# A change to a kernel

A Trainium2 kernel in raw Bass. Each change is traced through the code before it is run; then its result is given, and at the end why.

## The inputs

From the reference program:

~~~python
kernel_name = 'mk_conv_seq_d1_conv_nchw256_db4037'
_drawn_inputs = setup_inputs
def setup_inputs(seed: int = 0):
    np.random.seed(seed)
    _w = jnp.asarray
    def _rec_inputs():
        import jax
        import jax.numpy as jnp
        _gk = jax.random.key(seed)
        x = -7.109e-05 + 0.9999 * jax.random.normal(jax.random.fold_in(_gk, 1), (16, 256, 128, 128), jnp.float32)
        return x
    x = _rec_inputs()
    def _L0_conv_setup():
        import jax, jax.numpy as jnp
        import numpy as np
        EPS = 1e-12
        NUM_CLASSES = 80
        def _l2_normalize(x, axis):
            n = jnp.sqrt(jnp.sum(x * x, axis=axis, keepdims=True))
            return x / jnp.maximum(n, EPS)
        key = jax.random.key(seed)
        k1, k2, k3, k4 = jax.random.split(key, 4)
        B, C, H, W = (16, 256, 128, 128)
        N = NUM_CLASSES
        features = jax.random.normal(k1, (B, C, H, W), dtype=jnp.float32)
        centroids = jax.random.normal(k2, (N, C), dtype=jnp.float32)
        fc_w = jax.random.normal(k3, (C, C, 1, 1), dtype=jnp.float32) * 0.02
        fc_b = jax.random.normal(k4, (C,), dtype=jnp.float32) * 0.01
        return {'features': features, 'centroids': centroids, 'fc_w': fc_w, 'fc_b': fc_b}
    _L0_conv_all = _L0_conv_setup()
    _L0_conv_in = {k: v for k, v in _L0_conv_all.items() if k in ('centroids', 'fc_w', 'fc_b', )}
    del _L0_conv_all
    return {
        "x": x,
        "L0_conv_centroids": _L0_conv_in["centroids"],
        "L0_conv_fc_w": _L0_conv_in["fc_w"],
        "L0_conv_fc_b": _L0_conv_in["fc_b"],
    }
def setup_inputs(seed=0):
    import zlib
    import numpy as np
    out = dict(_drawn_inputs(seed))
    spreads = {}
    factors = {}
    for name, (base, spread) in spreads.items():
        noise = np.random.default_rng([zlib.crc32(name.encode()), seed]).standard_normal(out[name].shape)
        drawn = base * np.exp(spread * noise) if base else spread * noise
        out[name] = jnp.asarray(drawn.astype(out[name].dtype))
    for name, factor in factors.items():
        out[name] = (out[name] * factor).astype(out[name].dtype)
    return out
~~~

## The kernel

This version passes the check below.

~~~python
from contextlib import ExitStack
import concourse.bass as bass
from concourse import mybir
FP32 = mybir.dt.float32
FP32R = mybir.dt.float32r
BF16 = mybir.dt.bfloat16
I32 = mybir.dt.int32
U32 = mybir.dt.uint32
ALU = mybir.AluOpType
ACT = mybir.ActivationFunctionType
AX_X = mybir.AxisListType.X
EPS = 1e-12
def centre_smoothing_conv_kernel(nc, x, centroids, fc_w, fc_b, out):
    B, C, H, W = x.shape
    N = centroids.shape[0]
    O = fc_w.shape[0]
    P = 128
    KC = C // P
    OC = O // P
    PIX = 512
    T = PIX // P
    BLOCKS = H * W // PIX
    U = 4
    GROUPS = BLOCKS // U
    CX = C + 2
    TOTAL = B * BLOCKS
    GATHER = BLOCKS
    BLEND = BLOCKS + 2
    CONV = BLOCKS + 3
    STORE = BLOCKS + 4
    RING = BLOCKS + 4
    RING_GROUPS = RING // U
    x_v = x.rearrange("b (k p) h w -> b p k (h w)", p=P)
    out_v = out.rearrange("b (k p) h w -> b p k (h w)", p=P)
    table = nc.dram_tensor("centre_table", [N, C], FP32, kind="Internal").ap()
    ctx = ExitStack()
    with ctx:
        def sb(name, shape, dt=FP32):
            return ctx.enter_context(nc.sbuf_tensor(name, shape, dt))
        def pb(name, shape, dt=FP32):
            return ctx.enter_context(nc.psum_tensor(name, shape, dt))
        def sem(name):
            return ctx.enter_context(nc.semaphore(name))
        image = sb("image", [P, RING, T, C])
        index = sb("index", [P, RING, T], U32)
        stage = sb("stage", [P, 2, KC, PIX])
        x_hi = sb("x_hi", [P, T, CX], FP32R)
        x_lo = sb("x_lo", [P, T, C], FP32R)
        mask = sb("mask", [P, T, N], FP32R)
        tied = sb("tied", [P, T, N], BF16)
        rank = sb("rank", [P, T, N], BF16)
        order = sb("order", [P, T, N], BF16)
        best = sb("best", [P, T])
        best_rank = sb("best_rank", [P, T])
        rows = sb("rows", [P, U, T], U32)
        blend = sb("blend", [P, U, T, C])
        square = sb("square", [P, T, C], BF16)
        distance = sb("distance", [P, 2, T])
        alpha = sb("alpha", [P, 2, T])
        y_hi = sb("y_hi", [P, KC, PIX], FP32R)
        y_lo = sb("y_lo", [P, KC, PIX], FP32R)
        result = sb("result", [P, 2, OC, PIX])
        centre = sb("centre", [N, C])
        count = sb("count", [N, 2])
        class_t = sb("class_t", [P, KC, N])
        w_hi = sb("w_hi", [P, KC, O], FP32R)
        w_lo = sb("w_lo", [P, KC, O], FP32R)
        bias = sb("bias", [P, OC])
        ident = sb("ident", [P, P])
        norm = sb("norm", [N, 6])
        cent_in = blend[0:N, 0, 0, :]
        cent_sq = blend[0:N, 1, 0, :]
        w_in = blend[:, 2, 0:KC, :]
        order_i = blend[:, 3].rearrange("p t c -> p (t c)")[:, 0:T * N].bitcast(I32)
        xt_ps = pb("xt_ps", [P, T, C])
        yt_ps = pb("yt_ps", [P, KC, PIX])
        conv_ps = pb("conv_ps", [P, OC, PIX])
        sim_ps = pb("sim_ps", [P, T, N])
        sum_bank = pb("sum_bank", [P, PIX])
        sum_ps = sum_bank[0:N, 0:CX]
        s_const = sem("s_const")
        s_in = sem("s_in")
        s_setup_act = sem("s_setup_act")
        s_setup_dve = sem("s_setup_dve")
        s_setup_pe = sem("s_setup_pe")
        s_load = [sem(f"s_load{n}") for n in range(2)]
        s_gather = [sem(f"s_gather{n}") for n in range(U)]
        s_store = [sem(f"s_store{n}") for n in range(2)]
        s_table = sem("s_table")
        s_rows = [sem(f"s_rows{n}") for n in range(2)]
        s_sim = sem("s_sim")
        s_xt = sem("s_xt")
        s_best = sem("s_best")
        s_mask = sem("s_mask")
        s_index = sem("s_index")
        s_kept = sem("s_kept")
        s_hi = sem("s_hi")
        s_lo = sem("s_lo")
        s_sum = sem("s_sum")
        s_cchain = sem("s_cchain")
        s_centre = sem("s_centre")
        s_delta = sem("s_delta")
        s_dist = sem("s_dist")
        s_alpha = sem("s_alpha")
        s_y = sem("s_y")
        s_yt = sem("s_yt")
        s_y_hi = sem("s_y_hi")
        s_y_lo = sem("s_y_lo")
        s_conv = sem("s_conv")
        s_result = sem("s_result")
        block = ctx.enter_context(nc.Block())
        def done(n, each=1):
            return (n + 1) * each
        def landed(n):
            return (n + 1) * 16
        def behind(b, j, u, lag):
            least = lambda v, low: v if isinstance(v, int) else low
            return least(b, 2) * BLOCKS + least(j, 1) * U + u >= lag
        def live(b, j, u, lag):
            if not isinstance(b, int):
                return True
            if isinstance(j, int):
                return 0 <= b * BLOCKS + j * U + u - lag < TOTAL
            if b == 0:
                return lag < U
            return b < B or lag >= BLOCKS
        def schedule(eng, step):
            def group(b, j):
                for u in range(U):
                    step(b, j, u)
            def image_steps(b):
                group(b, 0)
                with eng.Fori(1, GROUPS) as j:
                    group(b, j)
            image_steps(0)
            image_steps(1)
            with eng.Fori(2, B) as b:
                image_steps(b)
            image_steps(B)
            group(B, GROUPS)
        def nth(b, j, u):
            return b * BLOCKS + j * U + u
        def ring_group(b, j, ahead=0):
            return (b * GROUPS + j + ahead) % RING_GROUPS
        def blend_place(b, j, u):
            return ring_group(b, j) * U + u + 2 if u < 2 else ring_group(b, j, 1) * U + u - 2
        @block.sync
        def _(sp):
            sp.dma_start(cent_in, centroids).then_inc(s_in, 16)
            sp.dma_start(w_in, fc_w.rearrange("(k p) c h w -> p k (c h w)", p=P)).then_inc(s_in, 16)
            sp.dma_start(bias[:, :], fc_b.rearrange("(k p) -> p k", p=P),
                         allow_slow_non_contiguous=True).then_inc(s_in, 16)
            def step(b, j, u):
                i = nth(b, j, u)
                if live(b, j, u, 0):
                    if behind(b, j, u, 2):
                        sp.wait_ge(s_xt, done(i - 2))
                    sp.dma_start(stage[:, u % 2], x_v[b, :, :, bass.ds((j * U + u) * PIX, PIX)]).then_inc(s_load[u % 2], 16)
                if live(b, j, u, STORE):
                    n = i - STORE
                    b2, j2 = (b - 2, GROUPS - 1) if isinstance(j, int) and j == 0 else (b - 1, j - 1)
                    sp.wait_ge(s_result, done(n, OC))
                    sp.dma_start(out_v[b2, :, :, bass.ds((j2 * U + u) * PIX, PIX)], result[:, u % 2]
                                 ).then_inc(s_store[u % 2], 16)
            schedule(sp, step)
            for slot in range(2):
                sp.wait_ge(s_store[slot], landed(TOTAL // 2 - 1))
        @block.gpsimd
        def _(pool):
            nc.gpsimd.memset(ident[:, :], 0.0).then_inc(s_const, 1)
            pool.wait_ge(s_const, 1)
            nc.gpsimd.affine_select(out=ident[:, :], in_=ident[:, :], compare_op=ALU.not_equal, fill=1.0, base=0,
                                    pattern=[[-1, P]], channel_multiplier=1).then_inc(s_const, 1)
            nc.gpsimd.iota(order_i, pattern=[[0, T], [-1, N]], base=N, channel_multiplier=0).then_inc(s_const, 1)
            pool.wait_ge(s_const, 3)
            nc.gpsimd.tensor_copy(order[:, :, :].rearrange("p t n -> p (t n)"), order_i).then_inc(s_const, 1)
            nc.gpsimd.memset(x_hi[:, :, C:CX].bitcast(FP32), 1.0).then_inc(s_const, 1)
            def step(b, j, u):
                if not live(b, j, u, GATHER):
                    return
                n = nth(b, j, u) - GATHER
                fresh = isinstance(j, int) and j == 0 and u == 0
                if behind(b, j, u, GATHER + U):
                    pool.wait_ge(s_gather[u], landed(T * (b * GROUPS + j - GROUPS) - 1))
                    pool.wait_ge(s_yt, done(n - U, KC))
                if fresh and behind(b, j, u, GATHER + 1):
                    pool.wait_ge(s_gather[U - 1], landed(T * GROUPS * (b - 1) - 1))
                pool.wait_ge(s_index, done(n))
                kept = index[:, bass.ds(ring_group(b, j, 1) * U + u, 1)].rearrange("p a t -> p (a t)")
                nc.gpsimd.tensor_copy(rows[:, u, 0:T // 2], kept[:, 0:T // 2]).then_inc(s_rows[0], 1)
                if fresh:
                    pool.wait_ge(s_const, 5)
                    pool.wait_ge(s_centre, b)
                    pool.dma_start(table, centre[:, :]).then_inc(s_table, 16)
                    pool.wait_ge(s_table, landed(b - 1))
                nc.gpsimd.tensor_copy(rows[:, u, T // 2:T], kept[:, T // 2:T]).then_inc(s_rows[1], 1)
                pool.wait_ge(s_const, 5)
                pool.wait_ge(s_rows[0], done(n))
                pool.wait_ge(s_rows[1], done(n))
                for t in range(T):
                    pool.indirect_dma_start(blend[:, u, t, :], None, table,
                                            bass.IndirectOffsetOnAxis(rows[:, u, t:t + 1], 0)
                                            ).then_inc(s_gather[u], 16)
            schedule(pool, step)
        @block.scalar
        def _(act):
            act.wait_ge(s_in, 48)
            nc.scalar.activation(cent_sq, cent_in, ACT.Square, accum_out=norm[:, 0:1]).then_inc(s_setup_act, 1)
            act.wait_ge(s_setup_act, 1)
            nc.scalar.activation(norm[:, 1:2], norm[:, 0:1], ACT.Sqrt).then_inc(s_setup_act, 1)
            nc.scalar.activation(norm[:, 4:5], norm[:, 0:1], ACT.Exp, scale=-1.0)
            for k in range(KC):
                act.wait_ge(s_setup_pe, k + 1)
                nc.scalar.activation(w_hi[:, k, :], conv_ps[:, k, 0:O], ACT.Copy).then_inc(s_setup_act, 1)
            def step(b, j, u):
                i = nth(b, j, u)
                if live(b, j, u, STORE):
                    n = i - STORE
                    if behind(b, j, u, STORE + 2):
                        act.wait_ge(s_store[u % 2], landed((b * GROUPS + j) * 2 + u // 2 - STORE // 2 - 1))
                    for o in range(OC):
                        act.wait_ge(s_conv, done(n, OC) - OC + o + 1)
                        nc.scalar.activation(result[:, u % 2, o], conv_ps[:, o], ACT.Relu,
                                             bias=bias[:, o:o + 1]).then_inc(s_result, 1)
                if live(b, j, u, CONV):
                    n = i - CONV
                    if behind(b, j, u, CONV + 1):
                        act.wait_ge(s_conv, done(n - 1, OC))
                    for k in range(KC):
                        act.wait_ge(s_yt, done(n, KC) - KC + k + 1)
                        nc.scalar.activation(y_hi[:, k], yt_ps[:, k], ACT.Copy).then_inc(s_y_hi, 1)
                if live(b, j, u, BLEND):
                    n = i - BLEND
                    act.wait_ge(s_delta, done(n))
                    for t in range(T):
                        nc.scalar.activation(square[:, t], blend[:, (u + 2) % U, t], ACT.Square,
                                             accum_out=distance[:, u % 2, t:t + 1]).then_inc(s_dist, 1)
                    act.wait_ge(s_dist, done(n, T))
                    if behind(b, j, u, BLEND + 2):
                        act.wait_ge(s_y, done(n - 2))
                    nc.scalar.activation(alpha[:, u % 2], distance[:, u % 2], ACT.Exp, scale=-1.0 / C).then_inc(s_alpha, 1)
                if live(b, j, u, 0):
                    act.wait_ge(s_xt, done(i))
                    if behind(b, j, u, RING):
                        act.wait_ge(s_y, done(i - RING))
                    nc.scalar.activation(image[:, bass.ds(ring_group(b, j) * U + u, 1)].rearrange("p a t c -> p (a t) c"),
                                         xt_ps[:, :, :], ACT.Copy).then_inc(s_kept, 1)
                    if behind(b, j, u, 1):
                        act.wait_ge(s_sum, done(i - 1))
                    nc.scalar.activation(x_hi[:, :, 0:C], xt_ps[:, :, :], ACT.Copy).then_inc(s_hi, 1)
            schedule(act, step)
        @block.vector
        def _(dve):
            squared, root, r, s = (norm[:, n:n + 1] for n in range(4))
            steps = [0]
            def then(ins):
                steps[0] += 1
                ins.then_inc(s_setup_dve, 1)
                dve.wait_ge(s_setup_dve, steps[0])
            dve.wait_ge(s_setup_act, 2)
            then(nc.vector.tensor_scalar(root, root, EPS, None, ALU.max))
            then(nc.vector.reciprocal(r, root))
            then(nc.vector.tensor_tensor(s, squared, r, ALU.mult))
            then(nc.vector.tensor_tensor(s, s, root, ALU.add))
            then(nc.vector.tensor_scalar(s, s, 0.5, EPS, ALU.mult, ALU.max))
            then(nc.vector.reciprocal(r, s))
            then(nc.vector.tensor_scalar(cent_sq, cent_in, r, None, ALU.mult))
            dve.wait_ge(s_setup_pe, KC + 1)
            then(nc.vector.tensor_copy(class_t[:, :, :], sim_ps[:, 0:KC, :]))
            for k in range(KC):
                dve.wait_ge(s_setup_act, 3 + k)
                then(nc.vector.tensor_tensor(w_lo[:, k, :], conv_ps[:, k, 0:O], w_hi[:, k, :].bitcast(FP32),
                                             ALU.subtract))
            dve.wait_ge(s_const, 5)
            def per_class(v):
                return v.unsqueeze(2).to_broadcast([P, T, N])
            def blended(b, j, u):
                return image[:, bass.ds(blend_place(b, j, u), 1)].rearrange("p a t c -> p (a t) c")
            def step(b, j, u):
                i = nth(b, j, u)
                if live(b, j, u, 1):
                    dve.wait_ge(s_hi, done(i - 1))
                    if behind(b, j, u, 2):
                        dve.wait_ge(s_sum, done(i - 2))
                    nc.vector.tensor_tensor(x_lo[:, :, :], xt_ps[:, :, :], x_hi[:, :, 0:C].bitcast(FP32),
                                            ALU.subtract).then_inc(s_lo, 1)
                if live(b, j, u, BLEND):
                    n = i - BLEND
                    slot = (u + 2) % U
                    dve.wait_ge(s_gather[slot], landed(T * ((b * GROUPS + j) - RING_GROUPS + (u + 2) // U + 1) - 1))
                    dve.wait_ge(s_kept, done(n))
                    nc.vector.tensor_tensor(blend[:, slot], blend[:, slot], blended(b, j, u), ALU.subtract).then_inc(s_delta, 1)
                if live(b, j, u, CONV):
                    n = i - CONV
                    if behind(b, j, u, CONV + 1):
                        dve.wait_ge(s_conv, done(n - 1, OC))
                    for k in range(KC):
                        dve.wait_ge(s_y_hi, done(n, KC) - KC + k + 1)
                        nc.vector.tensor_tensor(y_lo[:, k], yt_ps[:, k], y_hi[:, k].bitcast(FP32),
                                                ALU.subtract).then_inc(s_y_lo, 1)
                if isinstance(j, int) and j == 0 and u == 0 and live(b, j, u, 1):
                    dve.wait_ge(s_sum, done(i - 1))
                    nc.vector.tensor_scalar(count[:, 0:1], sum_ps[:, C:C + 1], 1.0, None, ALU.max).then_inc(s_cchain, 1)
                    dve.wait_ge(s_cchain, b * 2 - 1)
                    nc.vector.reciprocal(count[:, 1:2], count[:, 0:1]).then_inc(s_cchain, 1)
                    dve.wait_ge(s_cchain, b * 2)
                    if behind(b, j, u, BLOCKS + 1):
                        dve.wait_ge(s_table, landed(b - 2))
                    nc.vector.tensor_scalar(centre[:, :], sum_ps[:, 0:C], count[:, 1:2], None, ALU.mult).then_inc(s_centre, 1)
                if live(b, j, u, 0):
                    dve.wait_ge(s_sim, done(i))
                    nc.vector.reduce_max(best[:, :], sim_ps[:, :, :], AX_X).then_inc(s_best, 1)
                    dve.wait_ge(s_best, done(i, 4) - 3)
                    nc.vector.tensor_tensor(tied[:, :, :], sim_ps[:, :, :], per_class(best[:, :]), ALU.is_equal).then_inc(s_best, 1)
                    dve.wait_ge(s_best, done(i, 4) - 2)
                    nc.vector.tensor_tensor(rank[:, :, :], tied[:, :, :], order[:, :, :], ALU.mult).then_inc(s_best, 1)
                    dve.wait_ge(s_best, done(i, 4) - 1)
                    nc.vector.reduce_max(best_rank[:, :], rank[:, :, :], AX_X).then_inc(s_best, 1)
                    dve.wait_ge(s_best, done(i, 4))
                    if behind(b, j, u, 1):
                        dve.wait_ge(s_sum, done(i - 1))
                    nc.vector.tensor_tensor(mask[:, :, :], order[:, :, :], per_class(best_rank[:, :]), ALU.is_equal).then_inc(s_mask, 1)
                    if behind(b, j, u, RING):
                        dve.wait_ge(s_rows[1], done(i - RING))
                    nc.vector.tensor_scalar(index[:, bass.ds(ring_group(b, j) * U + u, 1)].rearrange("p a t -> p (a t)"),
                                            best_rank[:, :], -1.0, float(N), ALU.mult, ALU.add).then_inc(s_index, 1)
                if live(b, j, u, BLEND):
                    n = i - BLEND
                    slot = (u + 2) % U
                    dve.wait_ge(s_alpha, done(n))
                    place = blended(b, j, u)
                    for t in range(T):
                        last = nc.vector.scalar_tensor_tensor(blend[:, slot, t], blend[:, slot, t], alpha[:, u % 2, t:t + 1],
                                                              place[:, t], ALU.mult, ALU.add)
                    last.then_inc(s_y, 1)
            schedule(dve, step)
        @block.tensor
        def _(pe):
            pe.wait_ge(s_in, 48)
            pe.wait_ge(s_const, 5)
            for k in range(KC):
                for o in range(OC):
                    last = nc.tensor.transpose(conv_ps[:, k, o * P:(o + 1) * P], w_in[:, o, k * P:(k + 1) * P], ident[:, :])
                last.then_inc(s_setup_pe, 1)
            pe.wait_ge(s_setup_dve, 7)
            for k in range(KC):
                last = nc.tensor.transpose(sim_ps[:, k, :], cent_sq[:, k * P:(k + 1) * P], ident[0:N, 0:N])
            last.then_inc(s_setup_pe, 1)
            pe.wait_ge(s_setup_act, 4)
            pe.wait_ge(s_setup_dve, 10)
            def add_to_sums(n, first):
                pe.wait_ge(s_mask, done(n))
                pe.wait_ge(s_lo, done(n))
                for t in range(T):
                    nc.tensor.matmul(sum_ps, mask[:, t, :], x_hi[:, t, :], start=(first and t == 0), stop=False,
                                     skip_group_check=True)
                    last = nc.tensor.matmul(sum_ps[:, 0:C], mask[:, t, :], x_lo[:, t, :], start=False, stop=False,
                                            skip_group_check=True)
                last.then_inc(s_sum, 1)
            def step(b, j, u):
                i = nth(b, j, u)
                if live(b, j, u, CONV):
                    n = i - CONV
                    pe.wait_ge(s_y, done(n))
                    if behind(b, j, u, CONV + 1):
                        pe.wait_ge(s_y_lo, done(n - 1, KC))
                    for k in range(KC):
                        for t in range(T):
                            last = nc.tensor.transpose(yt_ps[:, k, t * P:(t + 1) * P], blend[:, (u + 1) % U, t, k * P:(k + 1) * P],
                                                       ident[:, :])
                        last.then_inc(s_yt, 1)
                if live(b, j, u, 0):
                    pe.wait_ge(s_load[u % 2], landed((b * GROUPS + j) * 2 + u // 2))
                    if behind(b, j, u, 1):
                        pe.wait_ge(s_best, done(i - 1, 4) - 2)
                    for t in range(T):
                        for k in range(KC):
                            last = nc.tensor.matmul(sim_ps[:, t, :], stage[:, u % 2, k, t * P:(t + 1) * P], class_t[:, k, :],
                                                    start=(k == 0), stop=(k == KC - 1))
                    last.then_inc(s_sim, 1)
                if live(b, j, u, 1):
                    first = isinstance(j, int) and j == 0 and u == 1
                    if first and behind(b, j, u, BLOCKS):
                        pe.wait_ge(s_centre, b)
                    add_to_sums(i - 1, first)
                if live(b, j, u, 0):
                    if behind(b, j, u, 1):
                        pe.wait_ge(s_lo, done(i - 1))
                    for t in range(T):
                        for k in range(KC):
                            last = nc.tensor.transpose(xt_ps[:, t, k * P:(k + 1) * P], stage[:, u % 2, k, t * P:(t + 1) * P],
                                                       ident[:, :])
                    last.then_inc(s_xt, 1)
                if live(b, j, u, CONV):
                    n = i - CONV
                    if behind(b, j, u, CONV + 1):
                        pe.wait_ge(s_result, done(n - 1, OC))
                    for k in range(KC):
                        pe.wait_ge(s_y_hi, done(n, KC) - KC + k + 1)
                        for o in range(OC):
                            for w in (w_hi, w_lo):
                                nc.tensor.matmul(conv_ps[:, o], w[:, k, o * P:(o + 1) * P], y_hi[:, k],
                                                 start=(k == 0 and w is w_hi), stop=False)
                    for k in range(KC):
                        pe.wait_ge(s_y_lo, done(n, KC) - KC + k + 1)
                        for o in range(OC):
                            last = nc.tensor.matmul(conv_ps[:, o], w_hi[:, k, o * P:(o + 1) * P], y_lo[:, k],
                                                    start=False, stop=(k == KC - 1))
                            if k == KC - 1:
                                last.then_inc(s_conv, 1)
            schedule(pe, step)
_INS = ["x", "L0_conv_centroids", "L0_conv_fc_w", "L0_conv_fc_b"]
def kernel(**inputs):
    import numpy as _np
    import concourse.bacc as _bacc
    from concourse import mybir as _mybir
    from concourse.bass_utils import run_bass_kernel_spmd as _run
    nc = _bacc.Bacc("TRN2", target_bir_lowering=False, num_devices=1)
    arrays, args = {}, []
    for name in _INS:
        a = _np.ascontiguousarray(inputs[name])
        arrays[f"in_{name}_dram"] = a
        args.append(nc.dram_tensor(f"in_{name}_dram", a.shape, _mybir.dt.from_np(a.dtype), kind="ExternalInput").ap())
    shape = inputs["x"].shape
    out_shape = (shape[0], inputs["L0_conv_fc_w"].shape[0], shape[2], shape[3])
    args.append(nc.dram_tensor("out_0_dram", out_shape, _mybir.dt.float32, kind="ExternalOutput").ap())
    centre_smoothing_conv_kernel(nc, *args)
    r = _run(nc, [arrays], core_ids=[0])
    return r.results[0]["out_0_dram"]
~~~

## The check

Each version is built for the chip and then run in the instruction-level simulator with its race detector on. The run must end, and the outputs must be finite and agree with the reference within bounds. A version can fail by a data race, a semaphore race, a deadlock, NaN or inf, wrong values, a read of memory that it has not written, or a refusal by the build. The simulator fills memory that was never written with NaN and refuses most reads of bytes that still belong to an earlier tile.

## Change 1, to the kernel above

~~~diff
--- before.py
+++ after.py
@@ -24,6 +24,7 @@
     GROUPS = BLOCKS // U
     CX = C + 2
     TOTAL = B * BLOCKS
+    ROWS = BLOCKS - 1
     GATHER = BLOCKS
     BLEND = BLOCKS + 2
     CONV = BLOCKS + 3
@@ -83,11 +84,11 @@
         s_setup_act = sem("s_setup_act")
         s_setup_dve = sem("s_setup_dve")
         s_setup_pe = sem("s_setup_pe")
-        s_load = [sem(f"s_load{n}") for n in range(2)]
+        s_load = [sem(f"s_load{n}") for n in range(U)]
         s_gather = [sem(f"s_gather{n}") for n in range(U)]
         s_store = [sem(f"s_store{n}") for n in range(2)]
         s_table = sem("s_table")
-        s_rows = [sem(f"s_rows{n}") for n in range(2)]
+        s_rows = sem("s_rows")
         s_sim = sem("s_sim")
         s_xt = sem("s_xt")
         s_best = sem("s_best")
@@ -140,10 +141,30 @@
             group(B, GROUPS)
         def nth(b, j, u):
             return b * BLOCKS + j * U + u
+        def alone(b, j, u):
+            return live(b, j, u, 0) and not live(b, j, u, CONV)
+        def first_image(b):
+            return isinstance(b, int) and b == 0
+        def stage_of(b, u):
+            if first_image(b) and u >= 2:
+                return blend[:, u].rearrange("p t c -> p (t c)").rearrange("p (k n) -> p k n", k=KC)
+            return stage[:, u % 2]
+        def xt_of(b, j, u):
+            if alone(b, j, u) and u % 2:
+                return yt_ps[:, :, :].rearrange("p k n -> p (k n)").rearrange("p (t c) -> p t c", t=T)
+            return xt_ps[:, :, :]
+        def before(b, j, u):
+            if u:
+                return b, j, u - 1
+            if isinstance(j, int) and j == 0:
+                return (b - 1 if isinstance(b, int) else b), GROUPS - 1, U - 1
+            return b, (j - 1 if isinstance(j, int) else j), U - 1
         def ring_group(b, j, ahead=0):
             return (b * GROUPS + j + ahead) % RING_GROUPS
         def blend_place(b, j, u):
             return ring_group(b, j) * U + u + 2 if u < 2 else ring_group(b, j, 1) * U + u - 2
+        def rows_place(b, j, u):
+            return ring_group(b, j, 1) * U + u + 1 if u + 1 < U else ring_group(b, j, 2) * U
         @block.sync
         def _(sp):
             sp.dma_start(cent_in, centroids).then_inc(s_in, 16)
@@ -153,9 +174,13 @@
             def step(b, j, u):
                 i = nth(b, j, u)
                 if live(b, j, u, 0):
-                    if behind(b, j, u, 2):
-                        sp.wait_ge(s_xt, done(i - 2))
-                    sp.dma_start(stage[:, u % 2], x_v[b, :, :, bass.ds((j * U + u) * PIX, PIX)]).then_inc(s_load[u % 2], 16)
+                    lag = U if first_image(b) else 2
+                    if behind(b, j, u, lag):
+                        sp.wait_ge(s_xt, done(i - lag))
+                    elif u >= 2:
+                        sp.wait_ge(s_const, 5)
+                        sp.wait_ge(s_setup_pe, KC)
+                    sp.dma_start(stage_of(b, u), x_v[b, :, :, bass.ds((j * U + u) * PIX, PIX)]).then_inc(s_load[u], 16)
                 if live(b, j, u, STORE):
                     n = i - STORE
                     b2, j2 = (b - 2, GROUPS - 1) if isinstance(j, int) and j == 0 else (b - 1, j - 1)
@@ -176,31 +201,46 @@
             nc.gpsimd.tensor_copy(order[:, :, :].rearrange("p t n -> p (t n)"), order_i).then_inc(s_const, 1)
             nc.gpsimd.memset(x_hi[:, :, C:CX].bitcast(FP32), 1.0).then_inc(s_const, 1)
             def step(b, j, u):
-                if not live(b, j, u, GATHER):
-                    return
-                n = nth(b, j, u) - GATHER
-                fresh = isinstance(j, int) and j == 0 and u == 0
-                if behind(b, j, u, GATHER + U):
-                    pool.wait_ge(s_gather[u], landed(T * (b * GROUPS + j - GROUPS) - 1))
-                    pool.wait_ge(s_yt, done(n - U, KC))
-                if fresh and behind(b, j, u, GATHER + 1):
-                    pool.wait_ge(s_gather[U - 1], landed(T * GROUPS * (b - 1) - 1))
-                pool.wait_ge(s_index, done(n))
-                kept = index[:, bass.ds(ring_group(b, j, 1) * U + u, 1)].rearrange("p a t -> p (a t)")
-                nc.gpsimd.tensor_copy(rows[:, u, 0:T // 2], kept[:, 0:T // 2]).then_inc(s_rows[0], 1)
-                if fresh:
+                i = nth(b, j, u)
+                n = i - GATHER
+                gathers = live(b, j, u, GATHER)
+                fresh = isinstance(j, int) and j == 0 and u == 0 and gathers
+                ahead = (u + 1) % U
+                if gathers:
+                    if behind(b, j, u, GATHER + 1):
+                        pool.wait_ge(s_rows, done(n, 2))
+                    if behind(b, j, u, GATHER + U):
+                        pool.wait_ge(s_yt, done(n - U, KC))
+                    elif u >= 2:
+                        pool.wait_ge(s_xt, done(BLOCKS - U + u))
+                    if fresh:
+                        if behind(b, j, u, GATHER + 1):
+                            pool.wait_ge(s_gather[U - 1], landed(T * GROUPS * (b - 1) - 1))
+                        pool.wait_ge(s_centre, b)
+                if gathers and not behind(b, j, u, GATHER + 1):
+                    pool.wait_ge(s_index, 1)
+                    nc.gpsimd.tensor_copy(rows[:, 0, :], index[:, 0, :]).then_inc(s_rows, 2)
+                    pool.wait_ge(s_rows, 2)
+                if gathers:
+                    if behind(b, j, u, ROWS + U):
+                        pool.wait_ge(s_gather[ahead], landed(T * ((b * GROUPS + j) - GROUPS + (u + 1) // U) - 1))
+                    else:
+                        pool.wait_ge(s_index, done(i - ROWS))
+                    kept = index[:, bass.ds(rows_place(b, j, u), 1)].rearrange("p a t -> p (a t)")
+                    if fresh:
+                        nc.gpsimd.tensor_copy(rows[:, ahead, 0:T // 2], kept[:, 0:T // 2]).then_inc(s_rows, 1)
+                        pool.wait_ge(s_const, 5)
+                        pool.dma_start(table, centre[:, :]).then_inc(s_table, 16)
+                        pool.wait_ge(s_table, landed(b - 1))
+                        nc.gpsimd.tensor_copy(rows[:, ahead, T // 2:T], kept[:, T // 2:T]).then_inc(s_rows, 1)
+                    else:
+                        nc.gpsimd.tensor_copy(rows[:, ahead, :], kept).then_inc(s_rows, 2)
+                if gathers:
                     pool.wait_ge(s_const, 5)
-                    pool.wait_ge(s_centre, b)
-                    pool.dma_start(table, centre[:, :]).then_inc(s_table, 16)
-                    pool.wait_ge(s_table, landed(b - 1))
-                nc.gpsimd.tensor_copy(rows[:, u, T // 2:T], kept[:, T // 2:T]).then_inc(s_rows[1], 1)
-                pool.wait_ge(s_const, 5)
-                pool.wait_ge(s_rows[0], done(n))
-                pool.wait_ge(s_rows[1], done(n))
-                for t in range(T):
-                    pool.indirect_dma_start(blend[:, u, t, :], None, table,
-                                            bass.IndirectOffsetOnAxis(rows[:, u, t:t + 1], 0)
-                                            ).then_inc(s_gather[u], 16)
+                    for t in range(T):
+                        pool.indirect_dma_start(blend[:, u, t, :], None, table,
+                                                bass.IndirectOffsetOnAxis(rows[:, u, t:t + 1], 0)
+                                                ).then_inc(s_gather[u], 16)
             schedule(pool, step)
         @block.scalar
         def _(act):
@@ -244,10 +284,10 @@
                     if behind(b, j, u, RING):
                         act.wait_ge(s_y, done(i - RING))
                     nc.scalar.activation(image[:, bass.ds(ring_group(b, j) * U + u, 1)].rearrange("p a t c -> p (a t) c"),
-                                         xt_ps[:, :, :], ACT.Copy).then_inc(s_kept, 1)
+                                         xt_of(b, j, u), ACT.Copy).then_inc(s_kept, 1)
                     if behind(b, j, u, 1):
                         act.wait_ge(s_sum, done(i - 1))
-                    nc.scalar.activation(x_hi[:, :, 0:C], xt_ps[:, :, :], ACT.Copy).then_inc(s_hi, 1)
+                    nc.scalar.activation(x_hi[:, :, 0:C], xt_of(b, j, u), ACT.Copy).then_inc(s_hi, 1)
             schedule(act, step)
         @block.vector
         def _(dve):
@@ -282,7 +322,7 @@
                     dve.wait_ge(s_hi, done(i - 1))
                     if behind(b, j, u, 2):
                         dve.wait_ge(s_sum, done(i - 2))
-                    nc.vector.tensor_tensor(x_lo[:, :, :], xt_ps[:, :, :], x_hi[:, :, 0:C].bitcast(FP32),
+                    nc.vector.tensor_tensor(x_lo[:, :, :], xt_of(*before(b, j, u)), x_hi[:, :, 0:C].bitcast(FP32),
                                             ALU.subtract).then_inc(s_lo, 1)
                 if live(b, j, u, BLEND):
                     n = i - BLEND
@@ -321,7 +361,7 @@
                         dve.wait_ge(s_sum, done(i - 1))
                     nc.vector.tensor_tensor(mask[:, :, :], order[:, :, :], per_class(best_rank[:, :]), ALU.is_equal).then_inc(s_mask, 1)
                     if behind(b, j, u, RING):
-                        dve.wait_ge(s_rows[1], done(i - RING))
+                        dve.wait_ge(s_rows, done(i - RING, 2))
                     nc.vector.tensor_scalar(index[:, bass.ds(ring_group(b, j) * U + u, 1)].rearrange("p a t -> p (a t)"),
                                             best_rank[:, :], -1.0, float(N), ALU.mult, ALU.add).then_inc(s_index, 1)
                 if live(b, j, u, BLEND):
@@ -364,18 +404,20 @@
                     pe.wait_ge(s_y, done(n))
                     if behind(b, j, u, CONV + 1):
                         pe.wait_ge(s_y_lo, done(n - 1, KC))
+                    else:
+                        pe.wait_ge(s_lo, done(i - 2))
                     for k in range(KC):
                         for t in range(T):
                             last = nc.tensor.transpose(yt_ps[:, k, t * P:(t + 1) * P], blend[:, (u + 1) % U, t, k * P:(k + 1) * P],
                                                        ident[:, :])
                         last.then_inc(s_yt, 1)
                 if live(b, j, u, 0):
-                    pe.wait_ge(s_load[u % 2], landed((b * GROUPS + j) * 2 + u // 2))
+                    pe.wait_ge(s_load[u], landed(b * GROUPS + j))
                     if behind(b, j, u, 1):
                         pe.wait_ge(s_best, done(i - 1, 4) - 2)
                     for t in range(T):
                         for k in range(KC):
-                            last = nc.tensor.matmul(sim_ps[:, t, :], stage[:, u % 2, k, t * P:(t + 1) * P], class_t[:, k, :],
+                            last = nc.tensor.matmul(sim_ps[:, t, :], stage_of(b, u)[:, k, t * P:(t + 1) * P], class_t[:, k, :],
                                                     start=(k == 0), stop=(k == KC - 1))
                     last.then_inc(s_sim, 1)
                 if live(b, j, u, 1):
@@ -384,11 +426,12 @@
                         pe.wait_ge(s_centre, b)
                     add_to_sums(i - 1, first)
                 if live(b, j, u, 0):
-                    if behind(b, j, u, 1):
-                        pe.wait_ge(s_lo, done(i - 1))
+                    lag = 2 if alone(b, j, u) else 1
+                    if behind(b, j, u, lag):
+                        pe.wait_ge(s_lo, done(i - lag))
                     for t in range(T):
                         for k in range(KC):
-                            last = nc.tensor.transpose(xt_ps[:, t, k * P:(k + 1) * P], stage[:, u % 2, k, t * P:(t + 1) * P],
+                            last = nc.tensor.transpose(xt_of(b, j, u)[:, t, k * P:(k + 1) * P], stage_of(b, u)[:, k, t * P:(t + 1) * P],
                                                        ident[:, :])
                     last.then_inc(s_xt, 1)
                 if live(b, j, u, CONV):
~~~

### Trace

1. The hunks, in order.
- `ROWS = BLOCKS - 1` = 31.
- `s_load` becomes four semaphores; `s_rows` becomes one.
- Helpers `alone`, `stage_of`, `xt_of`, `before`, `rows_place`: views of `blend`, `stage`, `yt_ps`, `xt_ps`, and an index slot.
- sync: load lag 4 in image 0, new target, new waits.
- gpsimd: rows are copied one tile ahead; `s_index` waits are mostly gone.
- scalar, vector: `xt_ps` becomes `xt_of`; the index reuse wait becomes `done(i - RING, 2)`.
- tensor: `s_lo` wait before the first `yt_ps` transposes, new `s_load` value, new operands, lag 2 or 1.

2. Constants: BLOCKS 32, GROUPS 8, T 4, KC 2, TOTAL 512, RING 36, RING_GROUPS 9, GATHER 32, BLEND 34, CONV 35, STORE 36. `alone` holds for i = 0..34: a symbolic j in image 0 gives `lag < U`, 35 < 4, false; in image 1 at j = 0, i - 35 is negative for u = 0..2. At i = 35 and for symbolic b it is false.

3. Loads. In image 0 tiles with u = 2, 3 land in `blend[:, 2]` and `blend[:, 3]`, 1024 fp32 each, viewed [P, 2, 512]: the size of a stage slot. Do they overwrite `w_in` or `order_i`? At i = 2, 3 the `elif u >= 2` branch waits `s_const` 5 (the copy out of `order_i` is increment 4) and `s_setup_pe` 2 (both groups of `w_in` transposes). Closed. `cent_in` and `cent_sq` lie in slots 0 and 1, untouched. Tile 4 waits `s_xt` done(0), the previous user of `stage[:, 0]`. At i = 32 the lag is 2: it waits tile 30, while the last user of `stage[:, 0]` was tile 28; i = 34 waits tile 32, its exact predecessor. Matmul reads precede the transposes on TensorE, whose matmuls complete in order.

4. Load counts: tensor waits `landed(b * GROUPS + j)`: i = 0 gives 16, i = 4 gives 32 on `s_load[0]`, i = 511 gives 2048 on `s_load[3]`, which is 128 loads. Could two loads on one semaphore be in flight? Tile i + 4 is issued after `s_xt` of tile i (image 0) or i + 2, and each implies the tensor engine's wait for load i. The Trainium skill's DMA page warns about exactly that sharing; here it does not arise.

5. Gather into blend slots that served as stage. At i = 34 pool waits `s_xt` done(30), at i = 35 done(31): the last tiles of blend 2 and 3. From i = 36 `s_yt` done(n - 4) applies. Slots 0 and 1 at i = 32, 33 come after `s_centre` 1, far past setup. No overlap remains.

6. Rows ahead. `rows_place` must be (i - 31) mod 36 = (i + 5) mod 36: u = 0..2 gives group + 1, place u + 1, which is i + 5; u = 3 gives group + 2, place 0, also i + 5. i = 32 copies tile 0 by `index[:, 0, :]` after `s_index` 1 and waits `s_rows` 2, then copies tile 1 in halves (`s_rows` 4). i = 33 waits done(1, 2) = 4 before gathering with `rows[:, 1]`. Every later step adds 2, the fresh step as 1 + 1. At n = 511 the wait is 1024, matching.

7. Overwriting `rows[:, ahead]` while a gather reads it? i = 35, ahead 0: landed(4 * (8 - 8 + 1) - 1) = 64, the four gathers of tile 0. i = 36, ahead 1: landed(4 * (9 - 8 + 0) - 1) = 64, tile 1. In general this covers tile n - 3. The same wait, a step before tile n + 1 is gathered, also keeps one batch per gather semaphore.

8. From i = 35 there is no `s_index` wait. Who guarantees index of tile n + 1? At i = 35 (tile 4) `s_centre` 1, waited at i = 32, was raised by vector after tiles 0..31. From i = 36 `s_yt` of n - 4 follows `s_y` of n - 4, raised by vector at step n + 30, after index n + 1 at step n + 1 on a strict FIFO engine. At i = 543 the copy names tile 512, which does not exist: slot 512 mod 36 = 8 holds tile 476, written and never rewritten, and `rows[:, 0]` is then unused; its wait is for tile 508's gather, already issued. Written bytes, no consumer.

9. Index reuse: vector at i = 36 waits `s_rows` 2, the copy of tile 0 made at pool step 32. In general the copy of tile i - 36 occurs at pool step i - 5. No cycle: that pool step waits for earlier gathers and `s_yt`, at a fresh step also for `s_centre` b and the table write, and at first for `s_index` and `s_xt`, all of which come from steps before vector's step i.

10. Table. The fresh step waits `s_gather[3]`, `s_centre` b, and slot 0's gather through the preceding step's `ahead`; slot 1 is now waited as well. Slot 2's tile n - 2: the fresh step has no wait on `s_gather[2]`. The Trainium skill gives no completion order between DMAs, yet the old waits had the same coverage for slot 2 and more gap for slot 1; the change narrows that exposure and adds none. The table write stays before this image's first gather, and `landed(b - 1)` still precedes it.

11. PSUM. `xt_ps` and `yt_ps` take 4096 B each, two banks apiece; both views are contiguous, and each 128-column transpose stays within a bank. Tiles 1, 3, ..., 33 use `yt_ps`. Can tensor overwrite it early? Alone steps wait `s_lo` done(i - 2), the previous user of that buffer; vector's `x_lo` comes after `s_hi`, which follows both scalar copies. At i = 35 transposes for `y` into `yt_ps` wait `s_lo` done(33), the last odd tile there. xt of tile 35 goes to `xt_ps` after `s_lo` done(34). No bank conflict follows.

12. Does vector read the right bank? `before(1, 0, 0)` = (0, 7, 3), tile 31, alone and odd: `yt_ps`. (1, 0, 2) gives tile 33: `yt_ps`. (1, 0, 3) gives 34: `xt_ps`. (1, j, 0) with symbolic j gives u = 3, not alone: `xt_ps`, right for tile 35 onward. (0, j, 0) with symbolic j gives odd and alone: `yt_ps`. (16, 0, 0) gives tile 511: `xt_ps`. All agree with the writer.

13. Deadlock: the new `s_lo` done(33) is raised at vector step 34, which needs scalar step 33 only. SP's setup waits depend on setup work, none of which needs tiles 2 or 3.

14. Legality: a compute increment of 2 on `s_rows`. The Trainium skill gives compute semaphores an increment of 1, while DMAs add 16; whether the builder refuses 2 is not shown. This is the residual doubt.

15. Forecast: a pass is expected. The riskiest new access is the index read without its own wait, closed by `pool.wait_ge(s_yt, done(n - U, KC))`; next, `yt_ps` at i = 35, closed by `pe.wait_ge(s_lo, done(i - 2))`.

Verdict before the run: it passes the check (chance of passing: 82 in 100).

### Result

The version passed the check. It also gave the right result on a Trainium2 chip.

## Why change 1 passed

A near version failed with a data race:

~~~text
PsumBankConflict: PSUM bank conflict (core 0): DVE READ(xt_ps) and the earlier Activation READ(xt_ps) both use PSUM bank 0, partitions 0-31, and nothing orders them: the earlier instruction is Activation instruction #7 and engine DVE is only synchronized with Activation instructions through #6.
Prior Instruction I-1091 : ACT Activation out=[dt.float32@image_set:[[36864, 128], [1, 1024]]] in=[dt.float32@xt_ps_set:[[1024, 128], [1, 1024]], 0, 1, 0] func=ActivationFunctionType.Copy  update:S[s_kept]++1
[cut]
~~~

From that version to this one (the hunks that bear on the fault; 4 others are left out):

~~~diff
--- before.py
+++ after.py
@@ -264,19 +282,11 @@
                 if live(b, j, u, 0):
                     act.wait_ge(s_xt, done(i))
-                    if behind(b, j, u, 1):
-                        act.wait_ge(s_sum, done(i - 1))
-                    nc.scalar.activation(x_hi[:, :, 0:C], xt_of(b, j, u), ACT.Copy).then_inc(s_hi, 1)
                     if behind(b, j, u, RING):
                         act.wait_ge(s_y, done(i - RING))
                     nc.scalar.activation(image[:, bass.ds(ring_group(b, j) * U + u, 1)].rearrange("p a t c -> p (a t) c"),
                                          xt_of(b, j, u), ACT.Copy).then_inc(s_kept, 1)
-                if live(b, j, u, ROWS):
-                    n = i - ROWS
-                    slot = (u + 1) % U
-                    if behind(b, j, u, ROWS + U):
-                        act.wait_ge(s_gather[slot], landed(T * ((b * GROUPS + j) - GROUPS + (u + 1) // U) - 1))
-                    act.wait_ge(s_index, done(n))
-                    nc.scalar.activation(rows[:, slot], index[:, bass.ds(rows_place(b, j, u), 1)].rearrange("p a t -> p (a t)"),
-                                         ACT.Copy).then_inc(s_rows, 1)
+                    if behind(b, j, u, 1):
+                        act.wait_ge(s_sum, done(i - 1))
+                    nc.scalar.activation(x_hi[:, :, 0:C], xt_of(b, j, u), ACT.Copy).then_inc(s_hi, 1)
             schedule(act, step)
         @block.vector
~~~

The easiest place to break is the pair of ScalarE reads of one transposed tile, both rewritten to `xt_of(b, j, u)`. VectorE reads the same tile for `x_lo`, ordered behind those two reads by `dve.wait_ge(s_hi, done(i - 1))` alone. The code keeps this safe by order: the `image` copy with `s_kept` comes first, and the `x_hi` copy with `s_hi` second. ScalarE is strict FIFO by the Trainium skill's PSUM page, so `s_hi` covers both reads.

The near version issued the `x_hi` copy first. Five ScalarE setup activations precede the loop, so #6 is that copy and #7 the `image` copy, as the printed `out=` on `image_set` and `s_kept` show. VectorE was synchronized through #6 only, hence "engine DVE is only synchronized with Activation instructions through #6". The message as shown does not print the VectorE instruction; the `x_lo` subtraction is the only VectorE instruction in the printed code that reads `xt_ps`.

The deciding rule comes from the message and that same page: two engines may not touch one bank and quadrant unordered, two reads included. The kernel before the change had the same safe order.

The other new risks also close. `yt_ps` is refilled at i = 35 only after `s_lo` done(33), and `index` is covered by `s_centre`, then `s_yt`.

The trace in hindsight. The forecast was right. Step 11 decided it with "`x_lo` comes after `s_hi`, which follows both scalar copies", the very order the near version broke, though step 15 ranked the index read and the `yt_ps` refill as riskier. Step 10 proves false on the table, and step 13 is incomplete: `x_lo` at vector step 34 also waits `s_sum` done(32), which tensor raises at its step 33, so no cycle follows. Step 14's doubt is settled for the build: increments of 2 on `s_rows` were accepted, although the Trainium skill says compute semaphores step by 1, and the chip result was right. Step 10's exposure of slots 2 and 1 to the table write does not exist, before the change or after it. The fresh step waits `s_centre` b, and vector raises that only after its BLEND waits on `s_gather` for tile n - 2 (slot 2, same step) and tile n - 3 (slot 1, one step earlier). Step 14 rested on unseen builder behaviour and said so.

To carry over. When an engine reads one PSUM bank and quadrant several times and another engine then reads it after a single semaphore, check that the increment covers the last of those reads, as one on that read or on a later compute instruction of that engine does, since two reads of one bank and quadrant also conflict.
